# Top-level driver of the hybrid kernel: straight-line stage calls in place of the phase string, allocation of the DRAM scratch tensors, and the row buffers lent to the weight transposition

A Trainium2 kernel in raw Bass, reviewed for correctness before it was run.

## The reference

~~~python
import numpy as np
import jax
import jax.numpy as jnp
def _softmax(x, axis=-1):
    return jax.nn.softmax(x, axis=axis)
def _gelu(x):
    return jax.nn.gelu(x, approximate=True)
def _silu(x):
    return jax.nn.silu(x)
def _sigmoid(x):
    return jax.nn.sigmoid(x)
def _layernorm(x, axis=-1, eps=1e-05):
    m = jnp.mean(x, axis=axis, keepdims=True)
    v = jnp.var(x, axis=axis, keepdims=True)
    return (x - m) / jnp.sqrt(v + eps)
def _scatter_add(tgt, idx, src, axis=0):
    return tgt.at[idx].add(src)
def _segment_sum(src, seg, n):
    return jax.ops.segment_sum(src, seg, n)
kernel_name = 'mk_hybrid_d1_jaxref_r4_dce767'
def setup_inputs(seed: int=0):
    np.random.seed(seed)
    _w = jnp.asarray
    def _L0_attn_a_setup():
        import jax, jax.numpy as jnp
        import numpy as np
        B, L, D, H = (8, 1024, 256, 16)
        DK = D // H
        key = jax.random.key(seed)
        x = jax.random.normal(key, (B, L, D), dtype=jnp.float32)
        return {'x': x}
    _L0_attn_a_in = _L0_attn_a_setup()
    def _L0_attn_b_setup():
        import jax, jax.numpy as jnp
        import numpy as np
        import math
        B, T, C = (4, 512, 256)
        H, DQK, DV = (16, 64, 64)
        key = jax.random.key(seed)
        k1, k2, k3, k4, k5 = jax.random.split(key, 5)
        x_q = jax.random.normal(k1, (B, T, C), dtype=jnp.float32)
        w_q = jax.random.normal(k2, (H, DQK, C), dtype=jnp.float32) / math.sqrt(C)
        w_k = jax.random.normal(k3, (H, DQK, C), dtype=jnp.float32) / math.sqrt(C)
        w_v = jax.random.normal(k4, (H, DV, C), dtype=jnp.float32) / math.sqrt(C)
        w_o = jax.random.normal(k5, (DV * H, C), dtype=jnp.float32) / math.sqrt(C)
        return {'x_q': x_q, 'w_q': w_q, 'w_k': w_k, 'w_v': w_v, 'w_o': w_o}
    _L0_attn_b_in = _L0_attn_b_setup()
    def _L0_ffn_setup():
        import jax, jax.numpy as jnp
        import numpy as np
        NUM_EXPERTS = 8
        EXPERT_CAPACITY = 2.0
        DIM = 256
        HIDDEN_DIM = 1024
        key = jax.random.key(seed)
        k_x, k_g, k_w1, k_w2 = jax.random.split(key, 4)
        n, t, d, f, e = (8, 256, DIM, HIDDEN_DIM, NUM_EXPERTS)
        x = jax.random.normal(k_x, (n, t, d), dtype=jnp.float32)
        gate_w = jax.random.normal(k_g, (e, d), dtype=jnp.float32) * 0.02
        w1 = jax.random.normal(k_w1, (e, d, f), dtype=jnp.float32) * 0.02
        w2 = jax.random.normal(k_w2, (e, f, d), dtype=jnp.float32) * 0.02
        return {'x': x, 'gate_w': gate_w, 'w1': w1, 'w2': w2}
    _L0_ffn_in = _L0_ffn_setup()
    _d = {'L0_attn_a_x': _L0_attn_a_in['x'], 'L0_attn_b_w_q': _L0_attn_b_in['w_q'], 'L0_attn_b_w_k': _L0_attn_b_in['w_k'], 'L0_attn_b_w_v': _L0_attn_b_in['w_v'], 'L0_attn_b_w_o': _L0_attn_b_in['w_o'], 'L0_ffn_gate_w': _L0_ffn_in['gate_w'], 'L0_ffn_w1': _L0_ffn_in['w1'], 'L0_ffn_w2': _L0_ffn_in['w2']}
    _x0 = _d['L0_attn_a_x']
    _d['L0_attn_a_x'] = jax.random.normal(jax.random.fold_in(jax.random.key(seed), 1), (4, 1024, 256), dtype=_x0.dtype)
    del _x0
    return _d
def reference(L0_attn_a_x, L0_attn_b_w_q, L0_attn_b_w_k, L0_attn_b_w_v, L0_attn_b_w_o, L0_ffn_gate_w, L0_ffn_w1, L0_ffn_w2):
    def _L0_attn_a_ref(x):
        import jax, jax.numpy as jnp
        import numpy as np
        B, L, D, H = (8, 1024, 256, 16)
        DK = D // H
        Bx, Lx, Dx = x.shape
        xh = x.reshape(Bx, Lx, H, DK).transpose(0, 2, 1, 3)
        m = xh.mean(axis=(0, 1))
        angle = jnp.clip(m @ m.T, -jnp.pi, jnp.pi)
        logits = jnp.sin(angle * 0.5) ** 2
        attn = jax.nn.softmax(logits, axis=-1)
        out = jnp.einsum('ij,bhjd->bhid', attn, xh)
        return out.transpose(0, 2, 1, 3).reshape(Bx, Lx, Dx)
    def _L0_attn_b_ref(x_q, w_q, w_k, w_v, w_o):
        import jax, jax.numpy as jnp
        import numpy as np
        import math
        B, T, C = (4, 512, 256)
        H, DQK, DV = (16, 64, 64)
        q = jnp.einsum('ntc,hdc->nhtd', x_q, w_q)
        k = jnp.einsum('ntc,hdc->nhtd', x_q, w_k)
        v = jnp.einsum('ntc,hdc->nhtd', x_q, w_v)
        a = jnp.einsum('nhtd,nhsd->nhts', q, k) / math.sqrt(q.shape[3])
        t = a.shape[2]
        causal_forbidden = jnp.arange(t)[:, None] < jnp.arange(t)[None, :]
        a = jnp.where(causal_forbidden[None, None], -jnp.inf, a)
        a = jax.nn.softmax(a, axis=3)
        y = jnp.einsum('nhts,nhsd->nthd', a, v).reshape(a.shape[0], t, -1)
        return y @ w_o
    def _L0_ffn_ref(x, gate_w, w1, w2):
        import jax, jax.numpy as jnp
        import numpy as np
        NUM_EXPERTS = 8
        EXPERT_CAPACITY = 2.0
        DIM = 256
        HIDDEN_DIM = 1024
        n, t, d = x.shape
        e = gate_w.shape[0]
        k = int(EXPERT_CAPACITY * t / e)
        scores = jnp.einsum('ntd,ed->nte', x, gate_w)
        probs = jax.nn.softmax(scores, axis=-1)
        g, m = jax.lax.top_k(probs.transpose(0, 2, 1), k)
        batch_idx = jnp.arange(n)[:, None, None]
        xin = x[batch_idx, m]
        h = jnp.einsum('nekd,edf->nekf', xin, w1)
        h = jax.nn.gelu(h, approximate=False)
        h = jnp.einsum('nekf,efd->nekd', h, w2)
        out_tok = g[..., None] * h
        out = jnp.zeros((n, t, d), dtype=x.dtype).at[batch_idx, m].add(out_tok)
        return out
    x = L0_attn_a_x
    x = x + _L0_attn_a_ref(_layernorm(x, axis=-1))
    x = x + _L0_ffn_ref(_layernorm(x, axis=-1), L0_ffn_gate_w, L0_ffn_w1, L0_ffn_w2)
    x = x + _L0_attn_b_ref(_layernorm(x, axis=-1), L0_attn_b_w_q, L0_attn_b_w_k, L0_attn_b_w_v, L0_attn_b_w_o)
    x = x + _L0_ffn_ref(_layernorm(x, axis=-1), L0_ffn_gate_w, L0_ffn_w1, L0_ffn_w2)
    return x
_drawn_inputs = setup_inputs
def setup_inputs(seed=0):
    import zlib
    import numpy as np
    out = dict(_drawn_inputs(seed))
    spreads = {}
    factors = {}
    for name, (base, spread) in spreads.items():
        noise = np.random.default_rng([zlib.crc32(name.encode()), seed]).standard_normal(out[name].shape)
        drawn = base * np.exp(spread * noise) if base else spread * noise
        out[name] = jnp.asarray(drawn.astype(out[name].dtype))
    for name, factor in factors.items():
        out[name] = (out[name] * factor).astype(out[name].dtype)
    return out
~~~

## The kernel before

This version passed the check below.

Parts that the change does not touch are left out, as marked.

~~~python
from contextlib import ExitStack
import numpy as np
import concourse.bass as bass
from concourse import mybir
F32 = mybir.dt.float32
F32R = mybir.dt.float32r
BF16 = mybir.dt.bfloat16
I32 = mybir.dt.int32
U32 = mybir.dt.uint32
ALU = mybir.AluOpType
ACT = mybir.ActivationFunctionType
AX = mybir.AxisListType
P = 128
BANK = 512
EPS = 1e-5
NEG = -3.0e38
class Step:
    def __init__(self, queue):
        self.queue, self.needed, self.value = queue, False, None
class Transfer:
    def __init__(self, sem, value):
        self.sem, self.value = sem, value
# ... lines 23 to 25 left out
class Queue:
# ... lines 27 to 38 left out
    def do(self, emit, *producers):
# ... lines 40 to 43 left out
        return step
    def dma(self, emit, sem, *producers):
        self.wait(*producers)
        sem.count += 16
        self.items.append(("dma", emit, sem.sem))
        return Transfer(sem.sem, sem.count)
    def number(self):
        n = 0
# ... lines 52 to 55 left out
    def play(self, engine):
        seen = {}
        for item in self.items:
            if item[0] == "wait":
                p = item[1]
                sem = p.queue.sem if isinstance(p, Step) else p.sem
                if seen.get(id(sem), 0) < p.value:
                    engine.wait_ge(sem, p.value)
                    seen[id(sem)] = p.value
            elif item[0] == "dma":
                item[1](engine).then_inc(item[2], 16)
            else:
                instruction = item[1](engine)
                if item[2].needed:
                    instruction.then_inc(self.sem, 1)
class Buffer:
# ... lines 72 to 76 left out
    def used_by(self, *steps):
        self.users += steps
class Ring:
    def __init__(self, buffers):
        self.buffers, self.n = list(buffers), 0
# ... lines 82 to 91 left out
    live = [[g, w] for g, w in streams]
    while live:
        for s in list(live):
            for _ in range(s[1]):
                try:
                    next(s[0])
                except StopIteration:
                    live.remove(s)
                    break
class Program:
    def __init__(self, nc, ctx, shapes):
        self.nc, self.ctx = nc, ctx
        self.B, self.L, self.D = shapes["x"]
        self.E, self.F = shapes["w1"][0], shapes["w1"][2]
        self.H, self.DH = shapes["w_q"][0], shapes["w_q"][1]
        self.CAP = 2 * self.L // self.E
        self.NBLK = self.L // P
        self.DT = self.D // P
        self.FT = self.F // P
        self.n_names = 0
        self.stored = {}
        self.rows_free = None
        self.normalized, self.rstd_user = {}, {}
        self.pe = Queue(self.semaphore("pe_done"))
        self.act = Queue(self.semaphore("act_done"))
        self.dve = Queue(self.semaphore("dve_done"))
        self.pool = Queue(self.semaphore("pool_done"))
        self.sp = Queue(self.semaphore("sp_done"))
        self.queues = [self.pe, self.act, self.dve, self.pool, self.sp]
        self.dma_sems = []
        self.psum_all = psum = self.psum("psum", [P, 8 * BANK])
        self.banks = [Buffer(psum[:, i * BANK:(i + 1) * BANK]) for i in range(8)]
    def semaphore(self, name):
        return self.ctx.enter_context(self.nc.semaphore(name))
    def dma_sem(self, name):
        s = DmaSem(self.semaphore(name))
        self.dma_sems.append(s)
        return s
    def sbuf(self, stack, name, shape, dtype=F32):
        self.n_names += 1
        return stack.enter_context(self.nc.sbuf_tensor(f"{name}_{self.n_names}", shape, dtype))
    def psum(self, name, shape):
        return self.ctx.enter_context(self.nc.psum_tensor(name, shape, F32))
    def barrier(self):
        last = [q.last for q in self.queues if q.last is not None]
        moved = [Transfer(s.sem, s.count) for s in self.dma_sems if s.count]
        for q in self.queues:
            q.wait(*last, *moved)
    def constants(self):
        pool, dve = self.pool, self.dve
        c = lambda name, shape, dtype=F32: self.sbuf(self.ctx, name, shape, dtype)
        self.ident = c("ident", [P, P])
        self.ident_b = c("ident_b", [P, P], BF16)
# ... lines 145 to 181 left out
        dve.do(lambda e: e.memset(self.zero_i[:], 0))
        for n, s in enumerate(self.SHIFTS):
            dve.do(lambda e, n=n, s=s: e.tensor_scalar(
                self.digit[:, n:n + 1], lane[:], self.NCAND - 1, s, ALU.bitwise_and, ALU.logical_shift_left))
    def layer_norm_pieces(self, x, y, stats, mv, rstd, nb, out, *ready):
# ... lines 187 to 199 left out
        for i in range(nb):
            if i % 2:
                out.append(dve.do(lambda e, i=i: e.tensor_scalar(
                    y[:, i, :], x[:, i, :], mv[:, i, 0:1], rstd[:, i:i + 1], ALU.subtract, ALU.mult), s))
            else:
                out.append(act.do(lambda e, i=i: e.activation(
                    y[:, i, :], x[:, i, :], ACT.Identity, bias=rstd[:, nb + i:nb + i + 1],
                    scale=rstd[:, i:i + 1]), s2))
            if i % 2:
                yield
    def normalize_rows(self, b, src, dst, buf, stats, mv, rstd, load_sem, store_sem, ready):
        rows = lambda a: a.rearrange("(n p) d -> p n d", p=P)
        s = self.sp.dma(lambda e: e.dma_start(buf.ap[:], rows(src[b * self.L:(b + 1) * self.L, :])),
                        load_sem, buf.take(), ready)
        for _ in range(4):
# ... lines 215 to 217 left out
        self.rstd_user[0] = norm[-2:]
        s = self.sp.dma(lambda e: e.dma_start(rows(dst), buf.ap[:]), store_sem, norm[-2:])
        buf.used_by(s)
        self.normalized[b] = s
    def layer_norm(self, x, y, stats, mv, rstd, nb, *ready):
        out = []
        for _ in self.layer_norm_pieces(x, y, stats, mv, rstd, nb, out, *ready):
            pass
        return out
    def stage_a(self, x_dram, out_dram, x_sem, out_sem, weights_stream):
        pe, act, dve, pool, sp = self.queues
        B, NBLK, D, DK = self.B, self.NBLK, self.D, 16
        H = D // DK
        half = BANK // D
        with ExitStack() as st:
            x = self.sbuf(st, "a_x", [P, B, NBLK, D])
            y = self.sbuf(st, "a_y", [P, NBLK, B, D])
            mix = self.sbuf(st, "a_mix", [P, NBLK, self.L])
            ang = [Buffer(self.sbuf(st, "a_ang", [P, self.L])) for _ in range(2)]
            stats = self.sbuf(st, "a_stats", [P, B, NBLK, 6])
            mv = self.sbuf(st, "a_mv", [P, B, NBLK, 2])
            rstd = self.sbuf(st, "a_rstd", [P, B, 2 * NBLK])
            msum = self.sbuf(st, "a_msum", [P, NBLK, DK])
            mT = self.sbuf(st, "a_mT", [DK, self.L])
            den = self.sbuf(st, "a_den", [P, NBLK])
            rden = self.sbuf(st, "a_rden", [P, NBLK])
            loads = []
            for b in range(B):
                loads.append(sp.dma(lambda e, b=b: e.dma_start(
                    x[:, b], x_dram[b * self.L:(b + 1) * self.L, :].rearrange("(n p) d -> p n d", p=P)), x_sem[b % 4]))
            norm = []
            halves = mix[:].rearrange("p n (h k) -> p (n h) k", k=BANK)
            weights = weights_stream(st, (halves[:, 0:NBLK], halves[:, NBLK:]))
            self.pump(weights)
            for b in range(B):
                norm += self.layer_norm(x[:, b], y[:, :, b, :], stats[:, b], mv[:, b], rstd[:, b], NBLK, loads[b])
                self.pump(weights)
            sums = []
            for n in range(NBLK):
                s = dve.do(lambda e, n=n: e.tensor_reduce(
                    msum[:, n, :], y[:, n].rearrange("p b (h k) -> p k b h", k=DK), AX.XY, ALU.add), norm[-2:])
                sums.append(dve.do(lambda e, n=n: e.tensor_scalar(msum[:, n, :], msum[:, n, :], 1.0 / (B * H), None,
                                                                  ALU.mult), s))
                self.pump(weights)
            for _ in weights:
                pass
            for c in range(2):
                bank = self.banks[c]
                pe.wait(bank.take())
                for n in range(4 * c, 4 * c + 4):
                    t = pe.do(lambda e, n=n, bank=bank: e.transpose(
                        bank.ap[0:DK, (n % 4) * P:(n % 4 + 1) * P], msum[:, n, :], self.ident[:]),
                        sums[n], pool.last if n == 0 else None)
                s = act.do(lambda e, c=c, bank=bank: e.copy(mT[:, c * BANK:(c + 1) * BANK], bank.ap[0:DK, :]), t)
                bank.used_by(s)
            mt_ready = s
            exps = []
            ring = Ring(self.banks[2:6])
            for n in range(NBLK):
                a = ang[n % 2]
                for c in range(2):
# ... lines 279 to 282 left out
                    s = dve.do(lambda e, a=a, c=c, bank=bank: e.tensor_scalar(
                        a.ap[:, c * BANK:(c + 1) * BANK], bank.ap, float(np.pi), float(-np.pi), ALU.min, ALU.max),
                        t, a.take() if c == 0 else None)
                    bank.used_by(s)
                s = act.do(lambda e, a=a: e.activation(a.ap[:], a.ap[:], ACT.Sin, scale=0.5), s)
                squarer = pool if n % 3 == 2 else dve
                s = squarer.do(lambda e, a=a, n=n: e.tensor_tensor(mix[:, n, :], a.ap[:], a.ap[:], ALU.mult), s,
                               self.weights_moved)
# ... lines 291 to 298 left out
            pe.wait(norm[-2:])
            ring = Ring(self.banks[0:6])
            for c in range(B // half):
                moved = []
                for i in range(NBLK):
                    bank = ring.next()
                    pe.wait(bank.take())
                    for j in range(NBLK):
                        pe.wait(done[j])
                        t = pe.do(lambda e, i=i, j=j, c=c, bank=bank: e.matmul(
                            bank.ap, mix[:, j, i * P:(i + 1) * P],
                            y[:, j, c * half:(c + 1) * half, :].rearrange("p b d -> p (b d)"),
                            start=(j == 0), stop=(j == NBLK - 1)))
                        if c:
                            yield
                    v = bank.ap.rearrange("p (b d) -> p b d", b=half)
                    xs = x[:, c * half:(c + 1) * half, i, :]
                    t = dve.do(lambda e, v=v, xs=xs, i=i: e.scalar_tensor_tensor(
                        out=xs, in0=v, scalar=rden[:, i:i + 1], in1=xs, op0=ALU.mult, op1=ALU.add), t, s)
                    bank.used_by(t)
                    for b in range(c * half, (c + 1) * half):
                        r0 = b * self.L + i * P
                        moved.append(sp.dma(lambda e, b=b, i=i, r0=r0: e.dma_start(
# ... lines 322 to 325 left out
    def route_tiles(self, st):
        t = {}
        sb = lambda n, s, d=F32: self.sbuf(st, n, s, d)
        B, NBLK, D, E = self.B, self.NBLK, self.D, self.E
# ... lines 330 to 363 left out
        return t
    def expert_tiles(self, st, t):
        sb = lambda n, s, d=F32: self.sbuf(st, n, s, d)
        t["whi"] = [Buffer(sb("f_whi", [P, 2, self.DT * self.F], F32R)) for _ in range(2)]
# ... lines 368 to 372 left out
    def route(self, pair, t, res_dram, ysc, tabs, sems):
        pe, act, dve, pool, sp = self.queues
        NBLK, D, E, DT, L = self.NBLK, self.D, self.E, self.DT, self.L
# ... lines 376 to 498 left out
        NV = 4 * NBLK * E
# ... lines 500 to 530 left out
        A, C = t["A"], t["C"]
        moved = []
        for i, b in enumerate(pair):
# ... lines 534 to 559 left out
            R = t["R"][i]
# ... lines 561 to 581 left out
        yield
    def load_expert(self, e_, t, w1, w2, sems):
        pe, act, dve, pool, sp = self.queues
        D, Fh, DT, FT = self.D, self.F, self.DT, self.FT
# ... lines 586 to 610 left out
    def experts(self, pairs, routed, t, w1, w2, ysc, res_dram, sems):
        pe, act, dve, pool, sp = self.queues
        D, DT, FT, E = self.D, self.DT, self.FT, self.E
# ... lines 614 to 655 left out
        for n, (pair, e_) in enumerate(work):
# ... lines 657 to 690 left out
            for f in range(FT):
                pe.wait(hready[f])
                hhi, hlo = t["hs"][f].ap
                for k in range(4):
                    bank = down[k // 2]
                    ks = slice(k * P, (k + 1) * P)
                    out = bank.ap[:, (k % 2) * D:(k % 2 + 1) * D]
                    for j, (h, w) in enumerate(((hhi, w2h), (hhi, w2l), (hlo, w2h))):
                        m = pe.do(lambda e, h=h, w=w, ks=ks, out=out, f=f, j=j, k=k: e.matmul(
                            out, h[:, ks], w[:, f, :], start=(f == 0 and j == 0 and k % 2 == 0),
# ... lines 701 to 707 left out
            for k in range(4):
# ... lines 709 to 711 left out
                s = act.do(lambda e, yo=yo, bank=bank, h=h, b=b, e_=e_: e.mul(
                    yo.ap[:], bank.ap[:, h * D:(h + 1) * D], t["tab"][b][:, e_, h, 1:2]), m, yo.take())
                bank.used_by(s)
                s = pool.dma(lambda e, yo=yo, b=b, h=h, e_=e_: e.indirect_dma_start(
                    out=res_dram[:, :], out_offset=bass.IndirectOffsetOnAxis(ap=t["row"][b][:, e_, h:h + 1], axis=0),
                    in_=yo.ap[:], in_offset=None, compute_op=ALU.add),
# ... lines 718 to 723 left out
    def stage_f(self, res_dram, gate_w, w1, w2, ysc, tabs, sems, before=None, t_in=None):
        pe, act, dve, pool, sp = self.queues
        with ExitStack() as st:
            t = self.route_tiles(st)
            self.route_banks = Ring(self.banks[6:8] if before is not None else self.banks)
            self.y_written, self.idx_ready, self.stored = {}, {}, {}
            self.added = {b: [] for b in range(self.B)}
            self.adding = {b: [] for b in range(self.B)}
            self.rstd_user, self.rw_user, self.onehot_user = {}, None, None
            self.loaded = self.used = self.through = 0
            self.weights = {}
            s = sp.dma(lambda e: e.dma_start(t["gate"][:], gate_w), sems["gate"])
            bank = self.route_banks.next()
            pe.wait(bank.take(), s)
            for dt in range(self.DT):
                m = pe.do(lambda e, dt=dt: e.transpose(
                    bank.ap[:, dt * self.E:(dt + 1) * self.E], t["gate"][:, dt * P:(dt + 1) * P],
                    self.ident[0:self.E, 0:self.E]))
            s = dve.do(lambda e: e.tensor_copy(t["gateT"][:], bank.ap[:, 0:self.DT * self.E].rearrange(
                "p (k e) -> p k e", e=self.E)), m)
            bank.used_by(s)
            pe.wait(s)
            pairs = [(2 * k, 2 * k + 1) for k in range(self.B // 2)]
            route = lambda pair: self.route(pair, t, res_dram, ysc, tabs, sems)
            first = route(pairs[0])
            order = [e_ for _ in pairs for e_ in range(self.E)]
            def load_ahead():
                for k, e_ in enumerate(order):
                    while self.through < k - 1:
                        yield
                    yield from self.load_expert(e_, t, w1, w2, sems)
            if before is not None:
                self.rows_free = t["xy"]
                self.weights_ahead = load_ahead()
                for n, _ in enumerate(before):
                    self.pump(first)
                    if n % 3 == 0:
                        self.pump(first)
                    if n == 8:
                        self.pump(self.weights_ahead)
            self.expert_tiles(st, t)
            if before is None:
                self.weights_ahead = load_ahead()
            for n, _ in enumerate(first):
                if n % 3 == 0 and 0 not in self.weights:
                    self.pump(self.weights_ahead)
            self.route_banks = Ring(self.banks[6:8])
            second = route(pairs[1])
            def later():
                yield from second
                self.normalized = {}
                if t_in is not None:
                    while self.through < self.E:
                        yield
                    yield from self.normalize_rows(0, res_dram, t_in, t["xy"].next(), t["stats"][0], t["mv"][0],
                                                   t["rstd"][0], sems["x"], sems["t_in"], self.added[0])
            later = later()
            def routed(pair):
                while pair[-1] not in self.idx_ready:
                    next(later)
            for _ in self.experts(pairs, routed, t, w1, w2, ysc, res_dram, sems):
                self.pump(self.weights_ahead)
                self.pump(later)
            for _ in later:
                pass
            self.barrier()
    @staticmethod
    def pump(gen):
        try:
            next(gen)
        except StopIteration:
            pass
    def transpose_weights(self, st, spare, weights, scratch, sems):
        pe, act, dve, pool, sp = self.queues
        NT = self.H * self.DH // P
        natural = self.rows_free or Ring([Buffer(self.sbuf(st, "w_nat", [P, NT, self.D])) for _ in range(2)])
        parts = Ring([Buffer(a.bitcast(F32R).rearrange("p n (t c j) -> p n t c j", t=2, c=self.DT)) for a in spare])
        ring = Ring(self.banks[6:8])
        def load(i):
            nat = natural.next()
            return nat, sp.dma(lambda e: e.dma_start(nat.ap[:], weights[i].rearrange("h d c -> (h d) c").rearrange(
                "(n p) c -> p n c", p=P)), sems["nat"][i], nat.take())
        loads = [load(0), load(1)]
        for i, (w, out) in enumerate(zip(weights, scratch)):
            yield
            prt = parts.next()
            nat, s = loads[i]
            act.wait(prt.take())
            for ct in range(self.DT):
                for c in range(NT // 4):
                    bank = ring.next()
                    pe.wait(bank.take(), s)
                    for n in range(4 * c, 4 * c + 4):
                        m = pe.do(lambda e, n=n, ct=ct, bank=bank, nat=nat: e.transpose(
                            bank.ap[:, (n % 4) * P:(n % 4 + 1) * P], nat.ap[:, n, ct * P:(ct + 1) * P], self.ident[:]))
                    v = bank.ap.rearrange("p (n j) -> p n j", j=P)
                    ns = slice(4 * c, 4 * c + 4)
# ... lines 821 to 825 left out
            nat.used_by(m)
            if i + 2 < len(weights):
                loads.append(load(i + 2))
            s = sp.dma(lambda e, prt=prt, out=out: e.dma_start(
                out.rearrange("n p k -> p n k"), prt.ap.rearrange("p n t c j -> p n (t c j)").bitcast(F32)),
                sems["wT"][i], d)
            prt.used_by(s)
        self.weights_moved = [u for b in parts.buffers for u in b.users]
    def stage_t(self, x_dram, x0_dram, out_dram, w_o, scratch, normal, sems):
        pe, act, dve, pool, sp = self.queues
        B, L, D, NBLK, DT, DH = self.B, self.L, self.D, self.NBLK, self.DT, self.DH
        NHP = self.H // 2
        NC = L // BANK
        KPC = BANK // P
        QROWS = DH + NBLK
        scale = 1.0 / float(np.sqrt(DH))
        with ExitStack() as st:
            sb = lambda n, s, d=F32: self.sbuf(st, n, s, d)
            xy = Buffer(sb("t_xy", [P, NBLK, D]))
            xres_r = Ring([Buffer(sb("t_xres", [P, KPC, D])) for _ in range(2)])
            xT = Buffer((sb("t_xThi", [P, DT, L], F32R), sb("t_xTlo", [P, DT, L], F32R)))
            stats, mv, rstd = sb("t_stats", [P, NBLK, 6]), sb("t_mv", [P, NBLK, 2]), sb("t_rstd", [P, 2 * NBLK])
            wo = sb("t_wo", [P, NHP, D])
            wq_r = Ring([Buffer(sb("t_wq", [P, 2, DT, P], F32R)) for _ in range(2)])
            wk_r = Ring([Buffer(sb("t_wk", [P, 2, DT, P], F32R)) for _ in range(2)])
            wv_r = Ring([Buffer(sb("t_wv", [P, 2, 2, DT, P], F32R)) for _ in range(2)])
            qk_weights = {}
            v_r = Ring([Buffer(sb("t_v", [P, NBLK, 4 * DH])) for _ in range(2)])
            heads = [[Buffer({k: sb("t_" + k, [P, L], F32R) for k in ("qa", "qb", "ka", "kb")}) for _ in range(2)]
                     for _ in range(2)]
            p_r = Ring([Buffer(sb("t_p", [P, 2, BANK])) for _ in range(3)])
            acc_r = Ring([Buffer(sb("t_acc", [P, 2, BANK])) for _ in range(2)])
            yT = [Buffer(sb("t_yT", [P, NHP, BANK])) for _ in range(NC)]
            pvs_r = Ring([Buffer(sb("t_pvs", [P, BANK])) for _ in range(2)])
            den_b = Buffer(sb("t_den", [P, BANK]))
            rden_r = Ring([Buffer(sb("t_rden", [P, BANK // 32])) for _ in range(2)])
            mask = sb("t_mask", [P, BANK])
            pick = sb("t_pick", [NBLK, NBLK, P])
            junk_r = Ring([Buffer(sb("t_junk", [P, BANK], BF16)) for _ in range(2)])
            mcol_r = Ring([Buffer(sb("t_mcol", [P, 2, NBLK])) for _ in range(2)])
            work = Ring([self.banks[0], self.banks[1], self.banks[7]])
            psum2 = lambda k: Buffer(self.psum_all[:, k * BANK:(k + 2) * BANK].rearrange("p (i q) -> p i q", i=2))
            st_banks = Ring([psum2(2), psum2(4)])
# ... lines 869 to 970 left out
            def load_qk(b, hp):
                wk, wq = wk_r.next(), wq_r.next()
                qk_weights[b, hp] = [wk, wq] + [sp.dma(lambda e, w=w, d=d: e.dma_start(
                    w.ap[:].rearrange("p t c j -> p (t c j)").bitcast(F32), d[hp]),
                    sems["wqk"][hp % 2][i], w.take()) for i, (w, d) in enumerate(((wk, scratch[1]), (wq, scratch[0])))]
            def load_v(g):
                wv = wv_r.next()
                return wv, sp.dma(lambda e: e.dma_start(
                    wv.ap[:].rearrange("p n t c j -> p n (t c j)").bitcast(F32),
                    scratch[2][2 * g:2 * g + 2].rearrange("n p k -> p n k")), sems["wv"][g % 2], wv.take())
            def value_pieces(hp):
                return 4 if hp == 0 else 2 if hp < NHP - 1 else 0
            def project(b, hp):
                nonlocal values
# ... lines 985 to 991 left out
                xhi, xlo = xT.ap
                half = hp % 2
                pair = heads[half]
                if (b, hp) == units[0]:
                    load_qk(b, hp)
# ... lines 997 to 1004 left out
                terms = [(0, xhi, 0), (1, xhi, 0), (0, xlo, 0), (0, xhi, 1), (1, xhi, 1), (0, xlo, 1)]
                out, late = [], []
                finish = None
                for is_q, w in enumerate((wk, wq)):
                    pe.wait(loads[is_q])
                    copies = []
                    for c in range(NC):
                        cs = slice(c * BANK, (c + 1) * BANK)
                        bank = work.next()
                        pe.wait(bank.take(), xT_ready[b][c])
                        for k, (pw, px, ct) in enumerate(terms):
                            m = pe.do(lambda e, w=w, pw=pw, px=px, ct=ct, k=k, cs=cs, bank=bank: e.matmul(
                                bank.ap, w.ap[:, pw, ct, :], px[:, ct, cs],
                                start=(k == 0), stop=(k == len(terms) - 1)))
                        hs = []
                        for i, hd in enumerate(pair):
                            src = bank.ap[i * DH:(i + 1) * DH, :]
                            hi = hd.ap["qa" if is_q else "ka"]
                            hs.append(act.do(lambda e, hi=hi, cs=cs, src=src: e.copy(hi[0:DH, cs], src), m))
                        copies.append(hs)
                        if finish:
                            finish()
                        def finish(is_q=is_q, cs=cs, bank=bank, hs=hs):
                            for i, hd in enumerate(pair):
                                src = bank.ap[i * DH:(i + 1) * DH, :]
                                hi = hd.ap["qa" if is_q else "ka"]
                                lo = hd.ap["qa"][DH:2 * DH, cs] if is_q else hd.ap["kb"][0:DH, cs]
                                d = dve.do(lambda e, lo=lo, hi=hi, cs=cs, src=src: e.tensor_tensor(
                                    lo, src, hi[0:DH, cs].bitcast(F32), ALU.subtract), hs[i])
                                out.append(d)
                            bank.used_by(d)
                        yield
                    w.used_by(m)
                    for i, hd in enumerate(pair):
                        src = hd.ap["qa" if is_q else "ka"][0:DH, :]
                        dup = hd.ap["qb"][0:DH, :] if is_q else hd.ap["ka"][DH:2 * DH, :]
                        (late if is_q else out).append(sp.dma(lambda e, dup=dup, src=src: e.dma_start(dup.bitcast(F32), src.bitcast(F32)),
                                          sems["dup"][half][i][is_q], [h[i] for h in copies]))
                for k in range(value_pieces(hp)):
                    late.append(next(values))
                    if finish:
                        finish()
                        finish = None
                    yield
                if finish:
                    finish()
                if hp == NHP - 1:
                    xT.used_by(pe.last)
                    values.close()
                qk_ready[b, hp], late_ready[b, hp] = out, late
            def maxima(b, hp):
                pe.wait(qk_ready[b, hp])
                out = []
                spread_rows = None
                for i, hd in enumerate(heads[hp % 2]):
                    t = hd.ap
                    mc = mcol_r.next()
                    dve.wait(mc.take())
                    for n in range(NBLK):
                        for c in range(n // KPC + 1):
# ... lines 1065 to 1069 left out
                            if c == n // KPC:
# ... lines 1071 to 1075 left out
                                junk.used_by(d)
                            else:
                                d = dve.do(lambda e, n=n, c=c, bank=bank, mc=mc: e.tensor_reduce(
                                    mc.ap[:, c, n:n + 1], bank.ap, AX.X, ALU.max), m)
# ... lines 1080 to 1190 left out
            def output(b, c, y_ready):
                rows = slice(b * L + c * BANK, b * L + (c + 1) * BANK)
                k_ = xres_r.n % 2
                xres = xres_r.next()
                s = sp.dma(lambda e: e.dma_start(xres.ap[:], x_dram[rows, :].rearrange("(n p) d -> p n d", p=P)),
                           sems["xr"][k_], xres.take())
                pe.wait(y_ready, wo_ready)
                for n in range(KPC):
# ... lines 1199 to 1207 left out
                    if n == KPC - 1:
                        yT[c].used_by(m)
                        s = sp.dma(lambda e: e.dma_start(
                            out_dram[rows, :].rearrange("(n p) d -> p n d", p=P), xres.ap[:]), sems["xo"][k_], d)
                        xres.used_by(s)
# ... lines 1213 to 1220 left out
            for _ in ahead(*units[0]):
                pass
            for n, unit in enumerate(units):
                coming = ahead(*units[n + 1]) if n + 1 < len(units) else iter(())
                hp = (unit[1] + 1) % NHP
                pieces = 2 * NC + value_pieces(hp) + 14 + 4 * (hp == 0)
                owed, halves = 0.0, 0
                for _ in attend(*unit):
                    owed += pieces / 20
                    while owed >= 1:
                        self.pump(coming)
                        owed -= 1
                    halves += 1
                    if behind and halves % 2 == 0:
                        self.pump(behind[0])
                    if extra and halves % 2:
                        try:
                            next(extra[0])
                        except StopIteration:
                            extra.pop(0)
                for _ in coming:
                    pass
            while due:
                tick()
            for stream in extra + behind:
                for _ in stream:
                    pass
            self.barrier()
PHASES = "AFTF"
def hybrid_kernel(nc, x, w_q, w_k, w_v, w_o, gate_w, w1, w2, out):
    B, L, D = x.shape
    E, _, Fh = w1.shape
    H = w_q.shape[0]
    rows = B * L
    scratch = lambda name, shape, dtype=F32: nc.dram_tensor(name, shape, dtype, kind="Internal").ap()
    n_f = PHASES.count("F")
    with ExitStack() as ctx:
        pr = Program(nc, ctx, dict(x=x.shape, w1=w1.shape, w_q=w_q.shape))
        sems = {n: pr.dma_sem("loaded_" + n) for n in ("x", "w1", "w2", "gate")}
        sems["wv"] = [pr.dma_sem(f"loaded_wv{i}") for i in range(2)]
        sems["xr"] = [pr.dma_sem(f"loaded_xres{i}") for i in range(2)]
        sems["xo"] = [pr.dma_sem(f"stored_x{i}") for i in range(2)]
        sems["wqk"] = [[pr.dma_sem(f"loaded_w{n}{i}") for n in "kq"] for i in range(2)]
        sems["dup"] = [[[pr.dma_sem(f"doubled_{n}{i}_{h}") for n in "kq"] for h in range(2)] for i in range(2)]
        sems["tab"] = [pr.dma_sem(f"moved_tab{i}") for i in range(2)]
        sems["fx"] = [pr.dma_sem(f"loaded_fx{i}") for i in range(2)]
        sems["y"] = [pr.dma_sem(f"stored_y{b}") for b in range(B)]
        sems["xg"] = [pr.dma_sem(f"gathered{i}") for i in range(8)]
        sems["add"] = [[pr.dma_sem(f"added{b}_{h}") for h in range(2)] for b in range(B)]
        a_x = [pr.dma_sem(f"a_x{b}") for b in range(B)]
        a_out = [pr.dma_sem(f"a_out{i}") for i in range(2)]
        sems["t_in"] = pr.dma_sem("stored_t_in")
        sems["nat"] = [pr.dma_sem(f"loaded_nat{i}") for i in range(3)]
        sems["wT"] = [pr.dma_sem(f"stored_wT{i}") for i in range(3)]
        pr.constants()
        pr.barrier()
        wT = [scratch(n, (H * pr.DH // P, P, 2 * pr.DT * P)) for n in ("wqT", "wkT", "wvT")]
        flat_x, flat_out = x.rearrange("b l d -> (b l) d"), out.rearrange("b l d -> (b l) d")
        res = scratch("res", (rows, D))
        f_round = 0
        t_in = scratch("t_in", (L, D))
        if "T" in PHASES:
            with ExitStack() as st:
                pass
        for n, phase in enumerate(PHASES):
            if phase == "A":
                before = pr.stage_a(flat_x, res if "T" in PHASES else flat_out, a_x, a_out,
                                    lambda st, spare: pr.transpose_weights(st, spare, (w_q, w_k, w_v), wT, sems))
                if PHASES[n + 1:n + 2] != "F":
                    for _ in before:
                        pass
            elif phase == "F":
                if f_round == 0:
                    ysc = [scratch(f"ysc{f_round}_{b}", (L, D)) for b in range(B)]
                tabs = [scratch(f"tab{f_round}_{b}", (E, 512)) for b in range(B)]
                f_round += 1
                pr.stage_f(flat_out if ("T" not in PHASES or "T" in PHASES[:n]) else res, gate_w, w1, w2,
                           ysc, tabs, sems, before if n == 1 else None,
                           t_in if PHASES[n + 1:n + 2] == "T" else None)
            else:
                ysc = [scratch(f"ysc{f_round}_{b}", (L, D)) for b in range(B)]
                pr.stage_t(res, t_in, flat_out, w_o, wT, ysc, sems)
        for q in pr.queues:
            q.number()
        block = ctx.enter_context(nc.Block())
        block.tensor(lambda e: pr.pe.play(e))
        block.scalar(lambda e: pr.act.play(e))
        block.vector(lambda e: pr.dve.play(e))
        block.gpsimd(lambda e: pr.pool.play(e))
        block.sync(lambda e: pr.sp.play(e))
NAMES = ["L0_attn_a_x", "L0_attn_b_w_q", "L0_attn_b_w_k", "L0_attn_b_w_v", "L0_attn_b_w_o",
         "L0_ffn_gate_w", "L0_ffn_w1", "L0_ffn_w2"]
def kernel(**inputs):
    import concourse.bacc as bacc
    from concourse.bass_utils import run_bass_kernel_spmd as run
    nc = bacc.Bacc("TRN2", target_bir_lowering=False, num_devices=1)
    arrays = {n: np.ascontiguousarray(inputs[n]) for n in NAMES}
    args = [nc.dram_tensor("in_" + n, a.shape, mybir.dt.from_np(a.dtype), kind="ExternalInput").ap()
            for n, a in arrays.items()]
    out = nc.dram_tensor("out", arrays[NAMES[0]].shape, F32, kind="ExternalOutput").ap()
    hybrid_kernel(nc, *args, out)
    r = run(nc, [{"in_" + n: a for n, a in arrays.items()}], core_ids=[0])
    return r.results[0]["out"]
~~~

## The change

The change removes the configurable `PHASES` string and writes the mixing, expert, attention and expert stages as four explicit calls. The DRAM scratch for the normalised rows and the routing tables is allocated up front, one set per expert round, with the table width derived from the expert capacity. The weight transposition always borrows the row buffers of the first expert stage, so the private `w_nat` fallback and the `st` argument go away. One long DMA call in the head projection is rewrapped.

~~~diff
--- before.py
+++ after.py
@@ -109,9 +109,9 @@
         self.DT = self.D // P
         self.FT = self.F // P
         self.n_names = 0
         self.stored = {}
-        self.rows_free = None
+        self.row_buffers = None
         self.normalized, self.rstd_user = {}, {}
         self.pe = Queue(self.semaphore("pe_done"))
         self.act = Queue(self.semaphore("act_done"))
         self.dve = Queue(self.semaphore("dve_done"))
@@ -246,9 +246,9 @@
                 loads.append(sp.dma(lambda e, b=b: e.dma_start(
                     x[:, b], x_dram[b * self.L:(b + 1) * self.L, :].rearrange("(n p) d -> p n d", p=P)), x_sem[b % 4]))
             norm = []
             halves = mix[:].rearrange("p n (h k) -> p (n h) k", k=BANK)
-            weights = weights_stream(st, (halves[:, 0:NBLK], halves[:, NBLK:]))
+            weights = weights_stream((halves[:, 0:NBLK], halves[:, NBLK:]))
             self.pump(weights)
             for b in range(B):
                 norm += self.layer_norm(x[:, b], y[:, :, b, :], stats[:, b], mv[:, b], rstd[:, b], NBLK, loads[b])
                 self.pump(weights)
@@ -752,9 +752,9 @@
                     while self.through < k - 1:
                         yield
                     yield from self.load_expert(e_, t, w1, w2, sems)
             if before is not None:
-                self.rows_free = t["xy"]
+                self.row_buffers = t["xy"]
                 self.weights_ahead = load_ahead()
                 for n, _ in enumerate(before):
                     self.pump(first)
                     if n % 3 == 0:
@@ -792,12 +792,12 @@
         try:
             next(gen)
         except StopIteration:
             pass
-    def transpose_weights(self, st, spare, weights, scratch, sems):
+    def transpose_weights(self, spare, weights, scratch, sems):
         pe, act, dve, pool, sp = self.queues
         NT = self.H * self.DH // P
-        natural = self.rows_free or Ring([Buffer(self.sbuf(st, "w_nat", [P, NT, self.D])) for _ in range(2)])
+        natural = self.row_buffers
         parts = Ring([Buffer(a.bitcast(F32R).rearrange("p n (t c j) -> p n t c j", t=2, c=self.DT)) for a in spare])
         ring = Ring(self.banks[6:8])
         def load(i):
             nat = natural.next()
@@ -1037,10 +1037,11 @@
                     w.used_by(m)
                     for i, hd in enumerate(pair):
                         src = hd.ap["qa" if is_q else "ka"][0:DH, :]
                         dup = hd.ap["qb"][0:DH, :] if is_q else hd.ap["ka"][DH:2 * DH, :]
-                        (late if is_q else out).append(sp.dma(lambda e, dup=dup, src=src: e.dma_start(dup.bitcast(F32), src.bitcast(F32)),
-                                          sems["dup"][half][i][is_q], [h[i] for h in copies]))
+                        (late if is_q else out).append(sp.dma(
+                            lambda e, dup=dup, src=src: e.dma_start(dup.bitcast(F32), src.bitcast(F32)),
+                            sems["dup"][half][i][is_q], [h[i] for h in copies]))
                 for k in range(value_pieces(hp)):
                     late.append(next(values))
                     if finish:
                         finish()
@@ -1245,16 +1246,14 @@
             for stream in extra + behind:
                 for _ in stream:
                     pass
             self.barrier()
-PHASES = "AFTF"
 def hybrid_kernel(nc, x, w_q, w_k, w_v, w_o, gate_w, w1, w2, out):
     B, L, D = x.shape
     E, _, Fh = w1.shape
     H = w_q.shape[0]
     rows = B * L
     scratch = lambda name, shape, dtype=F32: nc.dram_tensor(name, shape, dtype, kind="Internal").ap()
-    n_f = PHASES.count("F")
     with ExitStack() as ctx:
         pr = Program(nc, ctx, dict(x=x.shape, w1=w1.shape, w_q=w_q.shape))
         sems = {n: pr.dma_sem("loaded_" + n) for n in ("x", "w1", "w2", "gate")}
         sems["wv"] = [pr.dma_sem(f"loaded_wv{i}") for i in range(2)]
@@ -1276,31 +1275,16 @@
         pr.barrier()
         wT = [scratch(n, (H * pr.DH // P, P, 2 * pr.DT * P)) for n in ("wqT", "wkT", "wvT")]
         flat_x, flat_out = x.rearrange("b l d -> (b l) d"), out.rearrange("b l d -> (b l) d")
         res = scratch("res", (rows, D))
-        f_round = 0
+        normal = [[scratch(f"normal{r}_{b}", (L, D)) for b in range(B)] for r in range(2)]
+        tabs = [[scratch(f"tab{r}_{b}", (E, 4 * pr.CAP // 2)) for b in range(B)] for r in range(2)]
         t_in = scratch("t_in", (L, D))
-        if "T" in PHASES:
-            with ExitStack() as st:
-                pass
-        for n, phase in enumerate(PHASES):
-            if phase == "A":
-                before = pr.stage_a(flat_x, res if "T" in PHASES else flat_out, a_x, a_out,
-                                    lambda st, spare: pr.transpose_weights(st, spare, (w_q, w_k, w_v), wT, sems))
-                if PHASES[n + 1:n + 2] != "F":
-                    for _ in before:
-                        pass
-            elif phase == "F":
-                if f_round == 0:
-                    ysc = [scratch(f"ysc{f_round}_{b}", (L, D)) for b in range(B)]
-                tabs = [scratch(f"tab{f_round}_{b}", (E, 512)) for b in range(B)]
-                f_round += 1
-                pr.stage_f(flat_out if ("T" not in PHASES or "T" in PHASES[:n]) else res, gate_w, w1, w2,
-                           ysc, tabs, sems, before if n == 1 else None,
-                           t_in if PHASES[n + 1:n + 2] == "T" else None)
-            else:
-                ysc = [scratch(f"ysc{f_round}_{b}", (L, D)) for b in range(B)]
-                pr.stage_t(res, t_in, flat_out, w_o, wT, ysc, sems)
+        mixing = pr.stage_a(flat_x, res, a_x, a_out,
+                            lambda spare: pr.transpose_weights(spare, (w_q, w_k, w_v), wT, sems))
+        pr.stage_f(res, gate_w, w1, w2, normal[0], tabs[0], sems, before=mixing, t_in=t_in)
+        pr.stage_t(res, t_in, flat_out, w_o, wT, normal[1], sems)
+        pr.stage_f(flat_out, gate_w, w1, w2, normal[1], tabs[1], sems)
         for q in pr.queues:
             q.number()
         block = ctx.enter_context(nc.Block())
         block.tensor(lambda e: pr.pe.play(e))
~~~

## The check

The check is the build for the chip, then a run in the instruction-level simulator with its race detector on. The run must end, and the outputs must be finite and agree with the reference within bounds. The ways it can end:

A. it passes
B. a data race: two accesses to the same memory (SBUF, PSUM or DRAM) that nothing orders, a PSUM bank conflict among them
C. a semaphore race: a wait that different increments can meet, or an increment or clear that is not ordered with a wait and can change what the wait sees
D. deadlock or hang: instructions wait on each other for ever, whether the build finds the cycle, the simulator stops, or the run times out
E. NaN or inf turns up in an output or on the way
F. wrong values: finite, but they differ from the reference by more than the check allows
G. a read of memory that was never written or still holds another tile's data, or an access out of bounds
H. the build refuses the kernel: no space, an operand or instruction that the hardware rules do not allow, or a check of the builder such as low-precision accumulation
I. the chip stops the program with an error

## The review, before the run

The edit is meant to leave the recorded instruction streams as they were. The review therefore compares what each stage receives before and after, and when each Python value is read.

**Row buffers.** This place deserves the least trust. `natural = self.row_buffers` has no fallback, and `__init__` sets it to `None`.
- `stage_a` contains `yield`, so `pr.stage_a(...)` runs nothing when called. Its body starts at the first step of `for n, _ in enumerate(before)` in `stage_f`.
- That loop comes after `self.row_buffers = t["xy"]`. `transpose_weights` is also a generator, and its first line runs at `self.pump(weights)` inside `stage_a`, later still. The ring is therefore present.
- The old `self.rows_free or Ring(...)` chose the same ring, because a plain `Ring` object is truthy. The unseen lines of `Ring` would have to define a length or truth method for this to differ.
- Even then, sharing stays ordered. Loads wait on `nat.take()`, and the transposes register with `nat.used_by(m)`.
- All three visible uses of the old name are renamed. A use in an omitted line would raise an `AttributeError`, but none is in evidence.

**Callback signature.** `weights_stream((halves[...], halves[...]))` matches `lambda spare:`, which calls `transpose_weights(spare, (w_q, w_k, w_v), wT, sems)`. The removed `st` was used only by the dropped `w_nat` allocation.

**Stage arguments for "AFTF".**
- A: the output was `res` because "T" is in the string, and it is `res` now.
- First F (n = 1): `PHASES[:1]` is "A", so the tensor was `res`. `before` was passed, and the next phase is "T", so `t_in` was passed. The new call passes the same values.
- T: `(res, t_in, flat_out, w_o, wT, normal[1], sems)` matches the order of the signature.
- Second F (n = 3): `"T" in PHASES[:3]` gave `flat_out`, with no `before` and no `t_in`. The new call relies on the `None` defaults.

**Normalised-row scratch.** In the old code, the first F used `ysc0_*`. T then rebound `ysc` to `ysc1_*` with `f_round` at 1. The second F did not reallocate, so it read what T was given. The new code gives `normal[0]` to the first F, and `normal[1]` to both T and the second F. The pairing of T's writes with the second F's reads is kept, so no unwritten tensor is read.

**Table shape.** `CAP = 2 * 1024 // 8 = 256`, and `4 * 256 // 2 = 512`. The shape is still `(8, 512)` in fp32. Each round still has its own four tables.

**DRAM names and space.** `normal{r}_{b}` and `tab{r}_{b}` are unique. There are still eight 1 MiB row tensors and eight tables, and only the order of allocation moves. No address is computed across tensors in the visible code.

**SBUF and PSUM.** The `w_nat` fallback was not taken before, so SBUF use and the `n_names` numbering are unchanged. No bank ring or tile is touched.

**Semaphores.** No `do`, `dma` or `wait` is added, removed or reordered. `Queue.dma` still adds 16 per transfer. The rewrapped `sems["dup"]` call has the same lambda, semaphore and producers, and still goes to `late` or `out` by `is_q`. Increments and waits stay equal on every trip. `number()` and `play` are untouched.

**Removed dead code.** `n_f`, the empty `ExitStack` and the drain of `before` for a non-F successor had no effect with "AFTF". No visible line still refers to `PHASES`, `ysc` or `f_round` in the driver.

**Numerics.** The engine operations and operands are identical, so the results should match those of the passing version.

Chances: A 96%, B 0.7%, C 0.3%, D 0.4%, E 0.3%, F 0.7%, G 0.5%, H 1%, I 0.1%.

Forecast: A.

## The result

The version passed the check.

## Which parts matter

Each of these was run through the same check:

- the change without its part at lines 1041 to 1042 (from `(late if is_q else out).append(sp.dma(lambda e, dup=dup, src=src: e.dm`) of the kernel before: passed the check

## Why

The version holds because the four explicit calls record the same work as the old loop did for "AFTF". The places that could have changed it are below. Every broken variant named here is not run.

**Row buffers.** `natural = self.row_buffers` no longer has a fallback, so the ring must exist when that line runs.
- `stage_a` contains `yield`, so `mixing = pr.stage_a(...)` only creates a generator. Its body starts at `for n, _ in enumerate(before)` in `stage_f`, after `self.row_buffers = t["xy"]`.
- `transpose_weights` is a generator too. It starts at `self.pump(weights)` inside that body.
- Moving the assignment below the loop, or running `stage_a` eagerly before `stage_f`, would leave `None`. `natural.next()` would then raise an error while the kernel is being built.

**Sharing those buffers.** `rows_free` already supplied the same ring on the passing path, so the loan is not new. Transposition loads wait on `nat.take()`, and the PE reads are registered by `nat.used_by(m)`. `stage_a` drains the stream with `for _ in weights:` before its visible yields in the mixing loop. Dropping `nat.used_by(m)` would let a later taker overwrite rows that TensorE still has to read.

**Arguments of each stage.**
- The first expert stage got `res`, `before` and `t_in`, because `PHASES[:1]` holds no "T" and the next phase is "T".
- The attention stage got `res`, `t_in` and `flat_out`.
- The last expert stage got `flat_out` with neither optional argument.

The new calls pass exactly these. Giving the last stage `res` would have added its expert outputs to the wrong tensor.

**Normalised-row tensors.** The old loop allocated `ysc` for the first expert stage and again for the attention stage. The condition `if f_round == 0` kept the last expert stage from allocating a third set. So the last expert stage shared the list that the attention stage received. The new code keeps this with `normal[1]` in both calls. Passing `normal[0]` to one of them would have broken the pairing. How the last stage uses the list is in omitted lines, so the exact symptom cannot be stated.

**Table width.** `CAP` is 2 * 1024 // 8 = 256, so `4 * pr.CAP // 2` is 512, the old constant. There is still one table for each batch and round, named `tab{r}_{b}`.

**Counts and space.** Eight row tensors and eight tables existed before and exist now, and only names and allocation order differ. The `w_nat` branch was not taken before, so removing it frees no SBUF in this configuration. No visible `do`, `dma` or `wait` changed, so the increments and waits are the same.

**The rewrapped transfer.** The version without this part also passed. The part has the same lambda, semaphore and producers as before, and it does not bear on the outcome.

The evidence is three passing runs (the kernel before, the change, and the change without the rewrapped transfer) together with the visible code. No run isolates the row-buffer rename, the tensor pairing or the table width. The runs do not compare instruction streams either, so that they are identical is a conclusion from reading. Omitted lines could hold other uses of the changed names, but the pass shows that none broke the build.

## On a chip

The pass leaves open how the accumulating writes into `res_dram` behave on a chip. The Trainium skill's page "DMA: Bandwidth & Descriptors" says that an accumulate overlapping another access to the same bytes can lose a write on trn2, and the waits that order these writes are partly in omitted lines that the change does not touch. Nothing shown tests the new order of the DRAM allocations on a chip.

## The review in hindsight

The forecast was right. The deciding step was to evaluate the old phase loop for "AFTF" by hand and compare each call's arguments. In particular, it noted that T rebound `ysc` while "The second F did not reallocate, so it read what T was given." That is a place where a straight-line rewrite could easily have paired the wrong tensors.

The second useful step was dating the read of `self.row_buffers`: calling a generator function runs nothing, and the first step here comes after the assignment, so the missing fallback is harmless. The 512-column width was computed and not assumed.

The review called the row buffers the least trusted place. The lines it quoted closed that suspicion, and the passing build agrees.

## What to carry to other kernels

When a driver loop over a configuration string becomes explicit calls, evaluate every old condition for the one configuration in use and compare the arguments call by call, including variables that some trips rebind and others reuse. When a fallback is removed, find when the value is read: a line in a generator's body runs when the generator is stepped to it, at the first step or later, not at the call. When a literal becomes a formula, compute it with the real shapes.
